# A change to a kernel

A Trainium2 kernel in raw Bass. Each change is traced through the code before it is run; then its result is given, and at the end why.

## The inputs

From the reference program:

~~~python
kernel_name = 'mk_gnn_ffn_d2_gnn_r16_f707b8'
~~~

The reference program's inputs, by name, type and shape:

~~~text
x: float32 [3125, 256]
src: int32 [100000]
dst: int32 [100000]
edge_attr_64: float32 [100000, 64]
L0_gnn_W1: float32 [320, 512]
L0_gnn_b1: float32 [512]
L0_gnn_W2: float32 [512, 256]
L0_gnn_b2: float32 [256]
L0_ffn_gate_w: float32 [256, 16]
L0_ffn_gate_b: float32 [16]
L0_ffn_w1: float32 [16, 256, 512]
L0_ffn_w2: float32 [16, 256, 512]
L0_ffn_w3: float32 [16, 512, 256]
L1_gnn_W: float32 [256, 256]
L1_gnn_b: float32 [256]
L1_ffn_attention_mask: float32 [8, 1, 1, 256]
L1_ffn_wr: float32 [256, 1]
L1_ffn_br: float32 [1]
L1_ffn_w1: float32 [256, 1024]
L1_ffn_b1: float32 [1024]
L1_ffn_w2: float32 [1024, 256]
L1_ffn_b2: float32 [256]
~~~

## The kernel

This version passes the check below. Parts that the changes do not touch are left out, as marked.

~~~python
from contextlib import ExitStack
import concourse.bass as bass
from concourse import mybir
ALU = mybir.AluOpType
ACT = mybir.ActivationFunctionType
AX = mybir.AxisListType
F32 = mybir.dt.float32
BF16 = mybir.dt.bfloat16
F16 = mybir.dt.float16
I32 = mybir.dt.int32
U32 = mybir.dt.uint32
STOP = 9
SPLIT, SC_L0, SC_MLP, SC_GAP, SC_MOE = 2, 1, 18, 25, 8
N = 3125
NT = 25
D = 256
NE = 100000
E0 = 782
EL = NE - 127 * E0
EC = 784
GE = 1024
NG = 98
NQ = NG + NT - 1
LASTROW = (NE - GE) // 8
PADS = NG * GE - NE
RA = 6
NX = 16
HID = 512
NS = 64
SC = 1024
NV = 26
VW = NV * 128
NA = NT * 128 * VW
PADNODE = 4095
KEEP = 1561
LNEPS = 1e-5
class Token:
    def __init__(self, sem, val):
        self.sem, self.val = sem, val
class Queues:
    def __init__(self, sems):
        self.sems = sems
        self.count = {e: 0 for e in sems}
        self.todo = {e: [] for e in ("sp", "act", "pool", "dve", "pe")}
        self.dcount = {}
        self.last = {}
    def put(self, eng, fn, *after, sig=True, chain=None):
        if chain is None:
            chain = eng == "dve"
        after = [a for a in after if a is not None]
        if chain and self.count[eng]:
            after.append(Token(self.sems[eng], self.count[eng]))
        if sig:
            self.count[eng] += 1
        self.todo[eng].append((fn, after, (self.sems[eng], 1) if sig else None))
        return Token(self.sems[eng], self.count[eng])
    def ahead(self, eng, fn):
        self.todo[eng].append((fn, [], None))
    def dma(self, eng, sem, fn, *after):
        after = [a for a in after if a is not None]
        self.dcount[sem.name] = self.dcount.get(sem.name, 0) + 16
        self.todo[eng].append((fn, after, (sem, 16)))
        self.last[sem.name] = Token(sem, self.dcount[sem.name])
        return self.last[sem.name]
    def landed(self):
        return list(self.last.values())
    def run(self, eng, e):
        seen = {}
        for fn, after, inc in self.todo[eng]:
            for t in after:
                if seen.get(t.sem.name, 0) < t.val:
                    e.wait_ge(t.sem, t.val)
                    seen[t.sem.name] = t.val
            ins = fn(e)
            if inc:
                ins.then_inc(*inc)
def program(nc, x, src, dst, attr, gW1, gb1, gW2, gb2, gate_w, gate_b, ew1, ew2, ew3,
            cW, cb, amask, wr, br, fw1, fb1, fw2, fb2, out):
    ctx = ExitStack()
    with ctx:
        def sb(name, shape, dt=F32):
            return ctx.enter_context(nc.sbuf_tensor(name, shape, dt))
        def sem(name):
            return ctx.enter_context(nc.semaphore(name))
        PS = [ctx.enter_context(nc.psum_tensor(f"ps{i}", [128, 512], F32)) for i in range(8)]
        q = Queues({e: sem("s_" + e) for e in ("act", "pool", "dve", "pe")})
        put, dma = q.put, q.dma
        def V(fn, *after, **k):
            return put("dve", fn, *after, **k)
        def A(fn, *after, **k):
            return put("act", fn, *after, **k)
        def P(fn, *after, **k):
            return put("pe", fn, *after, **k)
        def G(fn, *after, **k):
            return put("pool", fn, *after, **k)
        X = sb("X", [128, NT, D])
        XB = sb("XB", [128, NT, D])
        ident = sb("ident", [128, 128])
        iof = sb("iof", [128, 128])
        iop = sb("iop", [128, 1])
        tri = sb("tri", [128, 128])
        low = sb("low", [128, 128])
        ones = sb("ones", [128, 128])
# ... lines 104 to 130 left out
        HB = 24000
# ... lines 132 to 134 left out
            def __init__(self, at=0):
                self.at = at
# ... lines 137 to 153 left out
        xs_d = nc.dram_tensor("xs_scr", [NS * 128, D], F32).ap()
        ys_d = nc.dram_tensor("ys_scr", [NS * 128, D], F32).ap()
        yt_d = nc.dram_tensor("yt_scr", [NT * 128, D], F32).ap()
        a_d = nc.dram_tensor("a_scr", [NA], F16).ap()
        dp_d = nc.dram_tensor("dp_scr", [NG * GE], I32).ap()
        wt_d = nc.dram_tensor("wt_scr", [NT * 128], F32).ap()
        def bc(ap, axis, n):
            v = ap.unsqueeze(axis)
            shape = list(v.shape)
            shape[axis] = n
            return v.broadcast_to(shape)
        s_ld = [sem(f"s_ld{i}") for i in range(8)]
        ca = Cut()
        azero = ca([VW], F16)
        early = ca.at
        dsti, srci, vi, v2, s1, s2 = (ca([EC], I32) for _ in range(6))
        dstf = ca([EC])
        junk = ca([EC], BF16)
        dv = ca([128])
        vrow = ca([128])
        vall = ca([NV])
        vc = ca([NV, 128], BF16)
        big = ca([NQ, NT - 1])
        neg1 = sb("neg1", [1, PADS], I32)
        t_neg = G(lambda e: e.memset(neg1[:, :], -1))
        t_azm = G(lambda e: e.memset(azero, 0.0))
        def edges(s_, to, frm):
            k = V(lambda e: e.memset(to[:, EL:EC], PADNODE))
            dma("sp", s_, lambda e: e.dma_start(to[0:127, 0:E0], frm[0:127 * E0].rearrange("(p c) -> p c", c=E0)), k)
            return dma("sp", s_, lambda e: e.dma_start(to[127:128, 0:EL], frm[127 * E0:NE].rearrange("(p c) -> p c", c=EL)))
        t_dst = edges(s_ld[0], dsti, dst)
        t_src = edges(s_ld[1], srci, src)
# ... lines 186 to 199 left out
        for i in range(32):
            t_zero = dma("sp", s_z, lambda e, i=i: e.dma_start(
                xs_d[i * 256:(i + 1) * 256, :].rearrange("(p r) d -> p (r d)", p=128), azf), t_azm)
        t_xz = V(lambda e: e.memset(X[:, NT - 1, :], 0.0))
        s_x = sem("s_x")
        dma("act", s_x, lambda e: e.dma_start(X[:, 0:NT - 1, :], x[0:(NT - 1) * 128, :].rearrange("(t p) d -> p t d", p=128)))
        t_x = dma("act", s_x, lambda e: e.dma_start(X[0:N - (NT - 1) * 128, NT - 1, :], x[(NT - 1) * 128:N, :]), t_xz)
        row = lambda v: v.rearrange("(a n) -> a n", a=1)
        dma("act", s_ld[2], lambda e: e.dma_start(w1a[:, :], gW1[0:64, :]))
        dma("act", s_ld[2], lambda e: e.dma_start(w1b[:, :, :], gW1[64:320, :].rearrange("(k p) n -> p k n", p=128)))
        dma("act", s_ld[2], lambda e: e.dma_start(w2g[:, :, :], gW2.rearrange("(k p) n -> p k n", p=128)))
        dma("act", s_ld[2], lambda e: e.dma_start(b1g[:, :], gb1.rearrange("(c p) -> p c", p=128), allow_slow_non_contiguous=True))
        dma("act", s_ld[2], lambda e: e.dma_start(b2g[:, :], row(gb2).broadcast_to([128, D])))
# ... lines 213 to 221 left out
        t_w1 = dma("act", s_ld[3], lambda e: e.dma_start(fb2r[:, :], row(fb2).broadcast_to([128, D])))
        def iota(ap, pattern, base=0, cm=0):
            return G(lambda e: e.iota(ap, pattern=pattern, base=base, channel_multiplier=cm,
                                      allow_small_or_imprecise_dtypes=True))
        ioq = ca([NQ])
        iog = ca([NG - 1])
        ioh = ca([NT - 1])
        io16 = sb("io16", [128, NX])
        io25 = sb("io25", [128, NT])
        iob25 = sb("iob25", [128, NT], BF16)
        iob8 = sb("iob8", [128, 128, 8], BF16)
        io64 = sb("io64", [128, NS])
        iota(iof[:, :], [[1, 128]])
        iota(iop[:, :], [[0, 1]], cm=1)
        iota(ioq, [[1, NQ]])
        iota(iog, [[GE, NG - 1]], base=GE)
        iota(ioh, [[1, NT - 1]], base=1)
        iota(io16[:, :], [[1, NX]])
        iota(io25[:, :], [[128, NT]])
        iota(iob25[:, :], [[1, NT]])
        iota(iob8[:, :, :], [[1, 128], [0, 8]])
        t_io = iota(io64[:, :], [[1, NS]])
        V(lambda e: e.memset(ones[:, :], 1.0))
        V(lambda e: e.memset(epsc[:, :], LNEPS))
        V(lambda e: e.tensor_scalar(ident[:, :], iof[:, :], iop[:, 0:1], None, ALU.is_equal), t_io)
        V(lambda e: e.tensor_scalar(tri[:, :], iof[:, :], iop[:, 0:1], None, ALU.is_gt))
        V(lambda e: e.tensor_scalar(low[:, :], iof[:, :], iop[:, 0:1], None, ALU.is_lt))
        t_cst = V(lambda e: e.tensor_scalar(padc[:, :], iop[:, :], float(N - (NT - 1) * 128), None, ALU.is_ge))
        cur = [keyA, keyB]
        slo = sb("slo", [128, EC], BF16)
        shi = sb("shi", [128, EC], BF16)
        acnt = sb("acnt", [128, EC], F16)
        vidx = sb("vidx", [128, NV], U32)
        def stage(kbit, jbit):
            a, b = cur
            j = 1 << jbit
            if kbit >= 10:
                va = a[:, :].rearrange("p (m two j) -> p m two j", two=2, j=j)
                vb = b[:, :].rearrange("p (m two j) -> p m two j", two=2, j=j)
                V(lambda e: e.tensor_tensor(vb[:, :, 0, :], va[:, :, 0, :], va[:, :, 1, :], ALU.min))
                V(lambda e: e.tensor_tensor(vb[:, :, 1, :], va[:, :, 0, :], va[:, :, 1, :], ALU.max), chain=False)
            else:
                k = 1 << kbit
                va = a[:, :].rearrange("p (g up m two j) -> p g up m two j", up=2, two=2, j=j, m=k // (2 * j))
                vb = b[:, :].rearrange("p (g up m two j) -> p g up m two j", up=2, two=2, j=j, m=k // (2 * j))
                ops = [(0, 0, ALU.min), (0, 1, ALU.max), (1, 0, ALU.max), (1, 1, ALU.min)]
                for i, (up, w, op) in enumerate(ops):
                    V(lambda e, up=up, w=w, op=op: e.tensor_tensor(
                        vb[:, :, up, :, w, :], va[:, :, up, :, 0, :], va[:, :, up, :, 1, :], op), chain=(i == 0))
            cur.reverse()
# ... lines 272 to 275 left out
        V(lambda e: e.tensor_scalar(s2, srci, 127, None, ALU.bitwise_and), chain=False)
        V(lambda e: e.tensor_scalar(v2, vi, 127, None, ALU.bitwise_and), chain=False)
        V(lambda e: e.tensor_scalar(vi, vi, 7, None, ALU.logical_shift_right))
        V(lambda e: e.scalar_tensor_tensor(key, s1, float(128 * VW), s2, ALU.mult, ALU.add))
        V(lambda e: e.scalar_tensor_tensor(key, v2, float(VW), key, ALU.mult, ALU.add))
        V(lambda e: e.scalar_tensor_tensor(key, vi, 128.0, key, ALU.mult, ALU.add))
        V(lambda e: e.tensor_copy(slo[:, :], s2))
        t_sk = V(lambda e: e.tensor_copy(shi[:, :], s1))
        for kbit in range(1, 11):
            for jbit in range(kbit - 1, -1, -1):
                stage(kbit, jbit)
        srt, same = cur
        V(lambda e: e.memset(same[:, 0:1], 0.0))
        V(lambda e: e.tensor_tensor(same[:, 1:EC + 1], srt[:, 1:EC + 1], srt[:, 0:EC], ALU.is_equal))
        V(lambda e: e.tensor_tensor_scan(acnt[:, :], same[:, 0:EC], ones[:, 0:1].broadcast_to([128, EC]), 0.0,
                                         ALU.mult, ALU.add))
        aidx = srt[:, 0:EC].bitcast(U32)
        t_idx = V(lambda e: e.scalar_tensor_tensor(aidx, same[:, 1:EC + 1], float(1 << 24), srt[:, 0:EC],
                                                   ALU.mult, ALU.add))
        s_A = [sem(f"s_A{i}") for i in range(4)]
        t_A = [None] * 4
        done = [0]
        def scatter(n):
            for c in range(done[0], min(done[0] + n, E0)):
                t_A[c % 4] = dma("pool", s_A[c % 4], lambda e, c=c: e.indirect_dma_start(
                    a_d.rearrange("(a b) -> a b", b=1), bass.IndirectOffsetOnAxis(ap=aidx[:, c:c + 1], axis=0),
                    acnt[:, c:c + 1], None, bounds_check=NA - 1, oob_is_err=False), t_idx, t_az)
            done[0] = min(done[0] + n, E0)
        t_v = iota(vall, [[128, NV]], cm=1)
        V(lambda e: e.tensor_copy(dv[:, 0:1], dsti[:, 0:1]))
        V(lambda e: e.tensor_tensor(dv[:, 0:1], dv[:, 0:1], iop[:, :], ALU.add))
        k = V(lambda e: e.tensor_scalar(dv, ident[:, :], dv[:, 0:1], None, ALU.mult))
        k = P(lambda e: e.matmul(PS[6][:, 0:128], ones[:, :], dv, start=True, stop=True), k)
        V(lambda e: e.tensor_copy(vrow, PS[6][:, 0:128]), k)
        V(lambda e: e.tensor_tensor(vc, bc(vall, 2, 128), bc(vrow, 1, NV), ALU.is_ge), t_v)
        V(lambda e: e.tensor_reduce(dv[:, 0:NV], vc, AX.X, ALU.add))
        V(lambda e: e.tensor_tensor(vall, vall, dv[:, 0:NV], ALU.subtract))
        V(lambda e: e.tensor_scalar(vall, vall, 1.0, 0.0, ALU.add, ALU.max))
        t_vidx = V(lambda e: e.tensor_scalar(vidx[:, :], vall, float(N - 1), None, ALU.min))
        cntp = ca([NT - 1])
        sta = ca([NT - 1])
        S = ca([NT])
        hq = ca([NQ])
# ... lines 319 to 325 left out
        Df = ca([GE])
        drel = ca([NQ, 8], BF16)
        tmp = ca([NQ])
        V(lambda e: e.tensor_copy(dstf, dsti), t_dst)
        for h in range(1, NT):
            t = V(lambda e, h=h: e.tensor_scalar(junk, dstf, 128.0 * h, 0.0, ALU.is_lt, ALU.add,
                                                 accum_out=cntp[:, h - 1:h]))
        t = P(lambda e: e.matmul(PS[3][:, 0:NT - 1], ones[:, :], cntp, start=True, stop=True), t)
        V(lambda e: e.tensor_copy(sta, PS[3][:, 0:NT - 1]), t)
        fl = big.rearrange("p a b -> p (a b)")[:, 0:(NT - 1) * (NG - 1)].rearrange("p (a b) -> p a b", b=NG - 1)
        V(lambda e: e.tensor_tensor(fl, bc(sta, 2, NG - 1), bc(iog, 1, NT - 1), ALU.is_ge))
        V(lambda e: e.tensor_reduce(S[:, 1:NT], fl, AX.X, ALU.add))
        V(lambda e: e.memset(S[:, 0:1], 0.0))
        V(lambda e: e.tensor_tensor(S[:, 1:NT], S[:, 1:NT], ioh, ALU.add))
# ... lines 340 to 347 left out
        V(lambda e: e.tensor_reduce(hq, big, AX.X, ALU.add))
        V(lambda e: e.tensor_tensor(tmp, ioq, hq, ALU.subtract))
        t_goff = V(lambda e: e.tensor_scalar(goff, tmp, 128.0, float(LASTROW), ALU.mult, ALU.min))
        V(lambda e: e.tensor_tensor(keep[:, 1:NQ], hq[:, 1:NQ], hq[:, 0:NQ - 1], ALU.is_equal))
        V(lambda e: e.tensor_scalar(qlast[:, 0:NT - 1], S[:, 1:NT], -1.0, None, ALU.add))
        V(lambda e: e.memset(qlast[:, NT - 1:NT], NQ - 1))
        t_Df = V(lambda e: e.tensor_scalar(Df[0:NQ, :], Di[0:NQ, :], hp128[0:NQ, 0:1], None, ALU.subtract), t_D)
        Dr = Df[0:NQ, :].rearrange("q (p r) -> q r p", r=8)
        t_dr = []
        for hf in range(2):
            for r in range(4):
# ... lines 359 to 362 left out
        def ln_stats(t, *after):
            V(lambda e: e.bn_stats(st6[:, t, :], X[:, t, :]), *after)
            return V(lambda e: e.bn_aggr(mv[:, t, :], st6[:, t, :]))
        def ln_scale(a, b, after):
            k = A(lambda e: e.activation(rs[:, a:b], mv[:, a:b, 1], ACT.Sqrt, bias=epsc[:, 0:1]), after)
            V(lambda e: e.reciprocal(rs[:, a:b], rs[:, a:b]), k)
            return ln_shift(a, b)
        def ln_shift(a, b):
            return V(lambda e: e.scalar_tensor_tensor(nm[:, a:b], mv[:, a:b, 0], -1.0, rs[:, a:b], ALU.mult, ALU.mult))
        def ln_apply(t, dest, *after):
            return A(lambda e: e.activation(dest, X[:, t, :], ACT.Identity, bias=nm[:, t:t + 1], scale=rs[:, t:t + 1]),
                     *after)
        for t in range(NT):
            k = ln_stats(t, t_x)
        k = ln_scale(0, NT, k)
        t_xh0 = [ln_apply(t, XB[:, t, :], k) for t in range(NT)]
        ring = ca([RA, 512])
        r1 = ca([2, 512])
        lo = ca([2, 8, 65], BF16)
        oh = ca([2, 128, 8], BF16)
        store = Cut(early)([NQ, 65])
        agg = sb("agg", [128, NT, 65])
        s_ring = [sem(f"s_ring{i}") for i in range(RA)]
        attr_v = attr.rearrange("(a r) f -> a (r f)", r=8)
        for s in range(2):
            t_lo1 = V(lambda e, s=s: e.memset(lo[:, s, :, 64:65], 1.0))
        ringb = ring.bitcast(BF16).rearrange("p a (r f two) -> p a r f two", two=2, f=64)
        r1b = r1.bitcast(BF16).rearrange("p a (r f two) -> p a r f two", two=2, f=64)
        ringf = ring.rearrange("p a (r f) -> p a r f", f=64)
        r1f = r1.rearrange("p a (r f) -> p a r f", f=64)
        t_mm, t_ld, t_st, t_r1 = {}, {}, {}, {}
        def load_attr(k):
            def go(e):
                r = e.value_load(goff[0:1, k:k + 1], min_val=0, max_val=LASTROW)
                return e.dma_start(ring[:, k % RA, :], attr_v[bass.ds(r, 128), :])
            t_ld[k] = dma("sp", s_ring[k % RA], go, t_goff, t_mm.get(k - RA))
        def split_attr(k):
            s = k % 2
            on = G if k % SPLIT == 0 else V
            t_r1[k] = on(lambda e: e.tensor_tensor(r1f[:, s, :, :], ringf[:, k % RA, :, :], ringb[:, k % RA, :, :, 1],
                                                   ALU.subtract), t_ld[k], t_mm.get(k - 2), chain=False)
        for k in range(RA):
            load_attr(k)
        split_attr(0)
        for k in range(NQ):
            s, z = k % 2, PS[k % 3]
            if k + 1 < NQ:
                split_attr(k + 1)
            t1 = V(lambda e, k=k, s=s: e.tensor_tensor(oh[:, s, :, :], iob8[:, :, :], bc(drel[:, k, :], 1, 128),
                                                       ALU.is_equal), t_mm.get(k - 2), *t_dr, chain=False)
            t2 = V(lambda e, s=s: e.tensor_tensor(lo[:, s, :, 0:64], r1f[:, s, :, :], r1b[:, s, :, :, 1],
                                                  ALU.subtract), t_r1[k], t_lo1, t_mm.get(k - 2), chain=False)
            for r in range(8):
                P(lambda e, s=s, r=r, z=z: e.matmul(z[:, 0:65], oh[:, s, :, r], lo[:, s, r, :], start=(r == 0),
                                                    stop=False), t2, t1, t_st.get(k - 3), sig=False)
                P(lambda e, s=s, r=r, z=z: e.matmul(z[:, 0:64], oh[:, s, :, r], r1b[:, s, r, :, 1], start=False,
                                                    stop=False), t_r1[k], sig=False)
                t3 = P(lambda e, k=k, s=s, r=r, z=z: e.matmul(z[:, 0:64], oh[:, s, :, r], ringb[:, k % RA, r, :, 1],
                                                              start=False, stop=(r == 7)), t_ld[k], sig=(r == 7))
# ... lines 422 to 437 left out
            def pick(e, h=h):
                r = e.value_load(qlast[0:1, h:h + 1], min_val=0, max_val=NQ - 1)
                return e.tensor_copy(agg[:, h, :], store[:, bass.ds(r, 1), :].rearrange("p a b -> p (a b)"))
# ... lines 441 to 446 left out
        ca = Cut()
        CT = ca([2, 3, 512])
        HT = ca([2, 4, 512])
# ... lines 450 to 458 left out
        def background():
            t_d = {}
            t_hh, oh_tok = {}, {}
            def count(c):
                for r in range(8):
                    t_d[c] = P(lambda e, c=c, r=r: e.matmul(
                        PS[7][:, 0:NT], ohl[:, c % 4, :, r], ohh[:, (c // 2) % 3, 8 * (c % 2) + r, :],
                        start=(c == 0 and r == 0), stop=(c == EC // 8 - 1 and r == 7)),
                        oh_tok[c], t_hh[c // 2], free.get(7), sig=(r == 7))
            for c in range(EC // 8):
                c2 = c // 2
                if c % 2 == 0:
                    t_hh[c2] = V(lambda e, c2=c2: e.tensor_tensor(
                        ohh[:, c2 % 3, :, :], bc(iob25[:, :], 1, 16), bc(shi[:, 16 * c2:16 * c2 + 16], 2, NT),
                        ALU.is_equal), t_d.get(c - 5), t_l0, chain=False)
                k1 = V(lambda e, c=c, s=s: e.tensor_tensor(
                    ohl[:, c % 4, :, :], iob8[:, :, :], bc(slo[:, 8 * c:8 * c + 8], 1, 128), ALU.is_equal),
                    t_d.get(c - 4), t_l0, chain=False)
                oh_tok[c] = k1
                if c:
                    count(c - 1)
                if c % 2:
                    yield
            count(EC // 8 - 1)
            k = V(lambda e: e.tensor_copy(dinv[:, :], PS[7][:, 0:NT]), t_d[EC // 8 - 1])
            V(lambda e: e.tensor_tensor(dinv[:, NT - 1:NT], dinv[:, NT - 1:NT], padc[:, :], ALU.add))
            k = A(lambda e: e.activation(dinv[:, :], dinv[:, :], ACT.Sqrt), Token(q.sems["dve"], q.count["dve"]))
            sorted_tok["dinv"] = V(lambda e: e.reciprocal(dinv[:, :], dinv[:, :]), k)
        bg = background()
        def step_bg(n):
            for _ in range(n):
                next(bg, None)
        free = {}
        def turned(bank, tiles, src_of, parts, *after):
            n = 128 * len(tiles)
            for j, t in enumerate(tiles):
                k = P(lambda e, j=j, t=t: e.transpose(PS[bank][0:parts, j * 128:(j + 1) * 128], src_of(t), ident[:, :]),
                      free.get(bank), *after, sig=(j == len(tiles) - 1))
            return k, n
# ... lines 498 to 511 left out
        def hidden(gi):
            g, s = groups[gi], gi % 2
            n = 128 * len(g)
            for c in range(4):
# ... lines 516 to 521 left out
                          t_w0, w, t_ct[(gi, i)], sig=(i == 2))
                t_ht[(gi, c)] = A(lambda e, c=c, z=z: e.activation(HT[:, s, c, 0:n], z[:, 0:n], ACT.Relu,
                                                                   bias=b1g[:, c:c + 1]), k, t_omm.get(gi - 2))
                step_bg(1)
            t_hmm[gi] = k
        def output(gi):
            g, s = groups[gi], gi % 2
            for j, t in enumerate(g):
                z = PS[2 + 3 * (t % 2)][:, 0:256]
                for c in range(4):
                    k = P(lambda e, j=j, c=c, z=z: e.matmul(z, HT[:, s, c, j * 128:(j + 1) * 128], w2g[:, c, :],
                                                            start=(c == 0), stop=(c == 3)), t_ht[(gi, c)],
                          t_x1.get(t - 2), sig=(c == 3))
                t_x1[t] = V(lambda e, t=t, z=z: e.tensor_tensor(X[:, t, :], X[:, t, :], z, ALU.add), k, t_xb[t])
                kk = ln_stats(t)
                step_bg(1)
            t_omm[gi] = k
            kk = ln_scale(g[0], g[-1] + 1, kk)
            for t in g:
                t_xh1[t] = ln_apply(t, XB[:, t, :], t_tp[(gi, 2)], kk)
# ... lines 542 to 569 left out
        def two_best(gi):
            a, b = groups[gi][0], groups[gi][-1] + 1
            V(lambda e: e.tensor_reduce(sm[:, a:b], lg[:, a:b, :], AX.X, ALU.max))
            k = V(lambda e: e.tensor_tensor(ex[:, a:b, :], lg[:, a:b, :], bc(sm[:, a:b], 2, NX), ALU.subtract))
            k = A(lambda e: e.activation(ex[:, a:b, :], ex[:, a:b, :], ACT.Exp), k)
            V(lambda e: e.tensor_reduce(sm[:, a:b], ex[:, a:b, :], AX.X, ALU.add), k)
            V(lambda e: e.reciprocal(sm[:, a:b], sm[:, a:b]))
            V(lambda e: e.tensor_tensor(ex[:, a:b, :], ex[:, a:b, :], bc(sm[:, a:b], 2, NX), ALU.mult))
            for t in range(a, b):
                V(lambda e, t=t: e.max(mx[:, t, :], ex[:, t, :]), chain=(t == a))
            for t in range(a, b):
                V(lambda e, t=t: e.max_index(mi[:, t, :], mx[:, t, :], ex[:, t, :]), chain=(t == a))
# ... lines 582 to 597 left out
        def finish(tok):
            dma("sp", s_out, lambda e: e.dma_start(out[0:(NT - 1) * 128, :].rearrange("(t p) d -> p t d", p=128),
                                                   X[:, 0:NT - 1, :]), tok)
            return dma("sp", s_out, lambda e: e.dma_start(out[(NT - 1) * 128:N, :], X[0:N - (NT - 1) * 128, NT - 1, :]), tok)
        def stages_after():
# ... lines 603 to 605 left out
            M = ca([NT * 2, NX])
# ... lines 607 to 662 left out
            NW = 3
            W1 = ca([NW, 2, HID])
            W2 = ca([NW, 2, HID])
            W3 = Cut(3072)([NW, 4, D])
            ca = Cut(0)
            xsb = ca([2, D])
            xT = ca([2, D])
            hs = ca([HID])
            hid = ca([HID])
            hT = ca([HID])
            yb = ca([2, D])
            assert ca.at <= 3072
            s_w = [[sem(f"s_w{j}{i}") for i in range(NW)] for j in range(3)]
            s_xs = [sem(f"s_xs{i}") for i in range(2)]
            s_ys = sem("s_ys")
            v1 = ew1.rearrange("e (k p) n -> p (e k) n", p=128)
            v2 = ew2.rearrange("e (k p) n -> p (e k) n", p=128)
            v3 = ew3.rearrange("e (k p) n -> p (e k) n", p=128)
            t_wl, t_xl, tB, tA, tC, tD, tx, thid, thT, tyb, tst = ({} for _ in range(11))
            e_reg = {}
            def loads(i):
                s = i % NW
                def w(v, W, n, first):
                    def go(e):
                        if first:
                            e_reg[i] = e.value_load(ei[0:1, i:i + 1], min_val=0, max_val=NX - 1)
                        return e.dma_start(W[:, s, :, :], v[:, bass.ds(e_reg[i] * n, n), :])
                    return go
                a = dma("sp", s_w[0][s], w(v1, W1, 2, True), t_ei, t_slot, tB.get(i - NW))
                b = dma("sp", s_w[1][s], w(v2, W2, 2, False), tB.get(i - NW))
                c = dma("sp", s_w[2][s], w(v3, W3, 4, False), tD.get(i - NW))
                t_wl[i] = (a, b, c)
            def load_x(i):
                t_xl[i] = dma("sp", s_xs[i % 2], lambda e: e.dma_start(xsb[:, i % 2, :], xs_d[i * 128:(i + 1) * 128, :]),
                              t_sc, tA.get(i - 2))
            def stA(i):
                for c in range(2):
                    tA[i] = P(lambda e, c=c: e.transpose(PS[4][:, c * 128:(c + 1) * 128],
                                                         xsb[:, i % 2, c * 128:(c + 1) * 128], ident[:, :]),
                              t_xl[i], tx.get(i - 1), sig=(c == 1))
                tx[i] = A(lambda e: e.activation(xT[:, i % 2, :], PS[4][:, 0:256], ACT.Identity), tA[i], tB.get(i - 2))
            def stB(i):
                s = i % NW
                for (b, W, j) in ((0, W1, 0), (2, W2, 1)):
                    for c in range(2):
                        k = P(lambda e, b=b, W=W, c=c: e.matmul(PS[b + i % 2][:, :], xT[:, i % 2, c * 128:(c + 1) * 128],
                                                                W[:, s, c, :], start=(c == 0), stop=(c == 1)),
                              tx[i], t_wl[i][j], thid.get(i - 2), sig=(c == 1))
                    if j == 0:
                        kh = k
                tB[i] = k
                ks = A(lambda e: e.activation(hs, PS[i % 2][:, :], ACT.Silu), kh, thid.get(i - 1))
                thid[i] = V(lambda e: e.tensor_tensor(hid, hs, PS[2 + i % 2][:, :], ALU.mult), ks, k,
                            tC.get(i - 1))
            def stC(i):
                for c in range(4):
                    tC[i] = P(lambda e, c=c: e.transpose(PS[5][:, c * 128:(c + 1) * 128], hid[:, c * 128:(c + 1) * 128],
                                                         ident[:, :]), thid[i], thT.get(i - 1), sig=(c == 3))
                thT[i] = A(lambda e: e.activation(hT, PS[5][:, :], ACT.Identity), tC[i], tD.get(i - 1))
            def stD(i):
                s = i % NW
                for c in range(4):
                    tD[i] = P(lambda e, c=c: e.matmul(PS[6][:, 0:256], hT[:, c * 128:(c + 1) * 128], W3[:, s, c, :],
                                                      start=(c == 0), stop=(c == 3)), thT[i], t_wl[i][2],
                              tyb.get(i - 1), sig=(c == 3))
                tyb[i] = V(lambda e: e.tensor_copy(yb[:, i % 2, :], PS[6][:, 0:256]), tD[i], tst.get(i - 2))
                tst[i] = dma("sp", s_yb[i % 2], lambda e: e.dma_start(ys_d[i * 128:(i + 1) * 128, :], yb[:, i % 2, :]),
                             tyb[i])
            s_yb = [sem(f"s_yb{i}") for i in range(2)]
            for i in range(min(NW, NS)):
                loads(i)
            load_x(0)
            load_x(1)
            stA(0)
            for i in range(NS + 1):
                if i + 1 < NS:
                    stA(i + 1)
                if i + 2 < NS:
                    load_x(i + 2)
                if i:
                    stC(i - 1)
                if i < NS:
                    stB(i)
                if i:
# ... lines 747 to 752 left out
            RG = 16
            gr = ca([RG, D])
            s_g = [sem(f"s_g{i}") for i in range(RG)]
            t_g, t_c2 = {}, {}
            def fetch(a):
                t_g[a] = dma("pool", s_g[a % RG], lambda e: e.indirect_dma_start(
                    gr[:, a % RG, :], None, ys_d, bass.IndirectOffsetOnAxis(ap=gidx[:, a:a + 1], axis=0)),
                    tst[NS - 1], tst[NS - 2], t_c2.get(a - RG), tD[NS - 1])
            for a in range(RG):
                fetch(a)
            for t in range(NT):
                for j in range(2):
                    a = 2 * t + j
                    t_c2[a] = V(lambda e, t=t, j=j, a=a: e.scalar_tensor_tensor(
                        X[:, t, :], gr[:, a % RG, :], top[:, t, j:j + 1], X[:, t, :], ALU.mult, ALU.add), t_g[a])
                    if a + RG < NT * 2:
                        fetch(a + RG)
                kk = ln_stats(t)
# ... lines 771 to 784 left out
            NAB = 3
# ... lines 786 to 797 left out
            def load_a(t):
                t_ab[t] = dma("sp", s_ab[t % NAB], lambda e: e.dma_start(
                    ab[:, t % NAB, :], a_d[t * 128 * VW:(t + 1) * 128 * VW].rearrange("(p c) -> p c", c=VW)),
                    *t_A, tD[NS - 1], t_ap.get(t - NAB))
            def apply(t):
                z = PS[5 + t % 2][:, 0:256]
                for j in range(NV):
                    lhs = ab[:, t % NAB, j * 128:(j + 1) * 128]
                    for i, (rhs, tok) in enumerate(((yhb[:, j, :, 1], t_yv[j]), (yrb[:, j, :, 1], t_yr[j]),
                                                    (yl[:, j, :], t_yl[j]))):
                        last_ = j == NV - 1 and i == 2
                        t_ap[t] = P(lambda e, lhs=lhs, rhs=rhs, z=z, i=i, j=j, last_=last_: e.matmul(
                            z, lhs, rhs, start=(i + j == 0), stop=last_), t_ab[t], tok, t_ev.get(t - 2), sig=last_)
                t_ev[t] = V(lambda e: e.tensor_tensor(XB[:, t, :], XB[:, t, :], z, ALU.add), t_ap[t], t_yt)
                if t + NAB < NT:
                    load_a(t + NAB)
# ... lines 814 to 854 left out
            def turn3(gi):
                g, s = groups[gi], gi % 2
                n = 128 * len(g)
                for c in range(2):
                    for j, t in enumerate(g):
                        kk = P(lambda e, c=c, j=j, t=t: e.transpose(PS[c][:, j * 128:(j + 1) * 128],
                                                                    XB[:, t, c * 128:(c + 1) * 128], ident[:, :]),
                               t_k3[gi], t_c1[(len(groups) - 1, c)], t_xt.get((gi - 1, c)), sig=(j == len(g) - 1))
                    t_xt[(gi, c)] = A(lambda e, c=c: e.activation(XT3[:, s, c, 0:n], PS[c][:, 0:n], ACT.Identity), kk,
                                      t_hm.get(gi - 2))
# ... lines 865 to 911 left out
            def rank(t):
                if t:
                    V(lambda e: e.tensor_scalar(junk2[:, 0:t * 128], wrf[:, 0:t * 128], wm[:, t:t + 1], 0.0, ALU.is_ge, ALU.add,
                                                accum_out=ra[:, 0, t:t + 1]), k)
                V(lambda e: e.tensor_scalar(junk2[:, t * 128:NT * 128], wrf[:, t * 128:NT * 128], wm[:, t:t + 1], 0.0,
                                            ALU.is_gt, ALU.add, accum_out=ra[:, 1, t:t + 1]), k)
                V(lambda e: e.scalar_tensor_tensor(junk2[:, 0:128], wrow[:, t, :], wm[:, t:t + 1], low[:, :], ALU.is_equal,
                                                   ALU.mult, accum_out=ra[:, 2, t:t + 1]))
# ... lines 920 to 939 left out
        def _(e):
            q.run("sp", e)
            for t in q.landed():
                e.wait_ge(t.sem, t.val)
        @block.gpsimd
        def _(e):
            q.run("pool", e)
        @block.scalar
        def _(e):
            q.run("act", e)
        @block.vector
        def _(e):
            q.run("dve", e)
        @block.tensor
        def _(e):
            q.run("pe", e)
_INS = ["x", "src", "dst", "edge_attr_64", "L0_gnn_W1", "L0_gnn_b1", "L0_gnn_W2", "L0_gnn_b2", "L0_ffn_gate_w",
        "L0_ffn_gate_b", "L0_ffn_w1", "L0_ffn_w2", "L0_ffn_w3", "L1_gnn_W", "L1_gnn_b", "L1_ffn_attention_mask",
        "L1_ffn_wr", "L1_ffn_br", "L1_ffn_w1", "L1_ffn_b1", "L1_ffn_w2", "L1_ffn_b2"]
_OUTS = [((3125, 256), "float32")]
def kernel(**inputs):
# ... lines 961 to 966 left out
    for name in _INS:
        a = _np.ascontiguousarray(inputs[name])
        arrays[f"in_{name}_dram"] = a
        args.append(nc.dram_tensor(f"in_{name}_dram", a.shape, _mybir.dt.from_np(a.dtype), kind="ExternalInput").ap())
    for i, (shape, dtype) in enumerate(_OUTS):
        args.append(nc.dram_tensor(f"out_{i}_dram", shape, _mybir.dt.from_np(_np.dtype(dtype)), kind="ExternalOutput").ap())
# ... lines 973 to 976 left out
~~~

## The check

Each version is built for the chip and then run in the instruction-level simulator with its race detector on. The run must end, and the outputs must be finite and agree with the reference within bounds. A version can fail by a data race, a semaphore race, a deadlock, NaN or inf, wrong values, a read of memory that it has not written, or a refusal by the build. The simulator fills memory that was never written with NaN and refuses most reads of bytes that still belong to an earlier tile.

## Change 1, to the kernel above

~~~diff
--- before.py
+++ after.py
@@ -167,12 +167,7 @@
         azero = ca([VW], F16)
         early = ca.at
         dsti, srci, vi, v2, s1, s2 = (ca([EC], I32) for _ in range(6))
-        dstf = ca([EC])
         junk = ca([EC], BF16)
-        dv = ca([128])
-        vrow = ca([128])
-        vall = ca([NV])
-        vc = ca([NV, 128], BF16)
         big = ca([NQ, NT - 1])
         neg1 = sb("neg1", [1, PADS], I32)
         t_neg = G(lambda e: e.memset(neg1[:, :], -1))
@@ -201,8 +196,10 @@
             t_zero = dma("sp", s_z, lambda e, i=i: e.dma_start(
                 xs_d[i * 256:(i + 1) * 256, :].rearrange("(p r) d -> p (r d)", p=128), azf), t_azm)
         t_xz = V(lambda e: e.memset(X[:, NT - 1, :], 0.0))
+        t_edges = [t_dst, t_src]
         s_x = sem("s_x")
-        dma("act", s_x, lambda e: e.dma_start(X[:, 0:NT - 1, :], x[0:(NT - 1) * 128, :].rearrange("(t p) d -> p t d", p=128)))
+        dma("act", s_x, lambda e: e.dma_start(X[:, 0:NT - 1, :], x[0:(NT - 1) * 128, :].rearrange("(t p) d -> p t d", p=128)),
+            *t_edges)
         t_x = dma("act", s_x, lambda e: e.dma_start(X[0:N - (NT - 1) * 128, NT - 1, :], x[(NT - 1) * 128:N, :]), t_xz)
         row = lambda v: v.rearrange("(a n) -> a n", a=1)
         dma("act", s_ld[2], lambda e: e.dma_start(w1a[:, :], gW1[0:64, :]))
@@ -226,6 +223,7 @@
         ioq = ca([NQ])
         iog = ca([NG - 1])
         ioh = ca([NT - 1])
+        ios = ca([NT - 1])
         io16 = sb("io16", [128, NX])
         io25 = sb("io25", [128, NT])
         iob25 = sb("iob25", [128, NT], BF16)
@@ -236,6 +234,7 @@
         iota(ioq, [[1, NQ]])
         iota(iog, [[GE, NG - 1]], base=GE)
         iota(ioh, [[1, NT - 1]], base=1)
+        iota(ios, [[-256, NT - 1]], base=-255)
         iota(io16[:, :], [[1, NX]])
         iota(io25[:, :], [[128, NT]])
         iota(iob25[:, :], [[1, NT]])
@@ -248,6 +247,7 @@
         V(lambda e: e.tensor_scalar(low[:, :], iof[:, :], iop[:, 0:1], None, ALU.is_lt))
         t_cst = V(lambda e: e.tensor_scalar(padc[:, :], iop[:, :], float(N - (NT - 1) * 128), None, ALU.is_ge))
         cur = [keyA, keyB]
+        v0 = sb("v0", [128, 1])
         slo = sb("slo", [128, EC], BF16)
         shi = sb("shi", [128, EC], BF16)
         acnt = sb("acnt", [128, EC], F16)
@@ -279,39 +279,14 @@
         V(lambda e: e.scalar_tensor_tensor(key, s1, float(128 * VW), s2, ALU.mult, ALU.add))
         V(lambda e: e.scalar_tensor_tensor(key, v2, float(VW), key, ALU.mult, ALU.add))
         V(lambda e: e.scalar_tensor_tensor(key, vi, 128.0, key, ALU.mult, ALU.add))
+        V(lambda e: e.tensor_tensor(v0[:, :], dsti[:, 0:1], iop[:, :], ALU.add), chain=False)
         V(lambda e: e.tensor_copy(slo[:, :], s2))
         t_sk = V(lambda e: e.tensor_copy(shi[:, :], s1))
-        for kbit in range(1, 11):
-            for jbit in range(kbit - 1, -1, -1):
-                stage(kbit, jbit)
-        srt, same = cur
-        V(lambda e: e.memset(same[:, 0:1], 0.0))
-        V(lambda e: e.tensor_tensor(same[:, 1:EC + 1], srt[:, 1:EC + 1], srt[:, 0:EC], ALU.is_equal))
-        V(lambda e: e.tensor_tensor_scan(acnt[:, :], same[:, 0:EC], ones[:, 0:1].broadcast_to([128, EC]), 0.0,
-                                         ALU.mult, ALU.add))
-        aidx = srt[:, 0:EC].bitcast(U32)
-        t_idx = V(lambda e: e.scalar_tensor_tensor(aidx, same[:, 1:EC + 1], float(1 << 24), srt[:, 0:EC],
-                                                   ALU.mult, ALU.add))
-        s_A = [sem(f"s_A{i}") for i in range(4)]
-        t_A = [None] * 4
-        done = [0]
-        def scatter(n):
-            for c in range(done[0], min(done[0] + n, E0)):
-                t_A[c % 4] = dma("pool", s_A[c % 4], lambda e, c=c: e.indirect_dma_start(
-                    a_d.rearrange("(a b) -> a b", b=1), bass.IndirectOffsetOnAxis(ap=aidx[:, c:c + 1], axis=0),
-                    acnt[:, c:c + 1], None, bounds_check=NA - 1, oob_is_err=False), t_idx, t_az)
-            done[0] = min(done[0] + n, E0)
-        t_v = iota(vall, [[128, NV]], cm=1)
-        V(lambda e: e.tensor_copy(dv[:, 0:1], dsti[:, 0:1]))
-        V(lambda e: e.tensor_tensor(dv[:, 0:1], dv[:, 0:1], iop[:, :], ALU.add))
-        k = V(lambda e: e.tensor_scalar(dv, ident[:, :], dv[:, 0:1], None, ALU.mult))
-        k = P(lambda e: e.matmul(PS[6][:, 0:128], ones[:, :], dv, start=True, stop=True), k)
-        V(lambda e: e.tensor_copy(vrow, PS[6][:, 0:128]), k)
-        V(lambda e: e.tensor_tensor(vc, bc(vall, 2, 128), bc(vrow, 1, NV), ALU.is_ge), t_v)
-        V(lambda e: e.tensor_reduce(dv[:, 0:NV], vc, AX.X, ALU.add))
-        V(lambda e: e.tensor_tensor(vall, vall, dv[:, 0:NV], ALU.subtract))
-        V(lambda e: e.tensor_scalar(vall, vall, 1.0, 0.0, ALU.add, ALU.max))
-        t_vidx = V(lambda e: e.tensor_scalar(vidx[:, :], vall, float(N - 1), None, ALU.min))
+        def sort_rows(a, b):
+            for kbit in range(a, b):
+                for jbit in range(kbit - 1, -1, -1):
+                    stage(kbit, jbit)
+        sort_rows(1, 10)
         cntp = ca([NT - 1])
         sta = ca([NT - 1])
         S = ca([NT])
@@ -326,12 +301,11 @@
         Df = ca([GE])
         drel = ca([NQ, 8], BF16)
         tmp = ca([NQ])
-        V(lambda e: e.tensor_copy(dstf, dsti), t_dst)
         for h in range(1, NT):
-            t = V(lambda e, h=h: e.tensor_scalar(junk, dstf, 128.0 * h, 0.0, ALU.is_lt, ALU.add,
-                                                 accum_out=cntp[:, h - 1:h]))
+            t = A(lambda e, h=h: e.activation(junk, dsti, ACT.Sign, bias=ios[:, h - 1:h], scale=2.0,
+                                              accum_out=cntp[:, h - 1:h]), t_dst, t_io, chain=True)
         t = P(lambda e: e.matmul(PS[3][:, 0:NT - 1], ones[:, :], cntp, start=True, stop=True), t)
-        V(lambda e: e.tensor_copy(sta, PS[3][:, 0:NT - 1]), t)
+        V(lambda e: e.tensor_scalar(sta, PS[3][:, 0:NT - 1], -0.5, 64.0 * EC, ALU.mult, ALU.add), t)
         fl = big.rearrange("p a b -> p (a b)")[:, 0:(NT - 1) * (NG - 1)].rearrange("p (a b) -> p a b", b=NG - 1)
         V(lambda e: e.tensor_tensor(fl, bc(sta, 2, NG - 1), bc(iog, 1, NT - 1), ALU.is_ge))
         V(lambda e: e.tensor_reduce(S[:, 1:NT], fl, AX.X, ALU.add))
@@ -351,6 +325,24 @@
         V(lambda e: e.tensor_tensor(keep[:, 1:NQ], hq[:, 1:NQ], hq[:, 0:NQ - 1], ALU.is_equal))
         V(lambda e: e.tensor_scalar(qlast[:, 0:NT - 1], S[:, 1:NT], -1.0, None, ALU.add))
         V(lambda e: e.memset(qlast[:, NT - 1:NT], NQ - 1))
+        sort_rows(10, 11)
+        srt, same = cur
+        V(lambda e: e.memset(same[:, 0:1], 0.0))
+        V(lambda e: e.tensor_tensor(same[:, 1:EC + 1], srt[:, 1:EC + 1], srt[:, 0:EC], ALU.is_equal))
+        V(lambda e: e.tensor_tensor_scan(acnt[:, :], same[:, 0:EC], ones[:, 0:1].broadcast_to([128, EC]), 0.0,
+                                         ALU.mult, ALU.add))
+        aidx = srt[:, 0:EC].bitcast(U32)
+        t_idx = V(lambda e: e.scalar_tensor_tensor(aidx, same[:, 1:EC + 1], float(1 << 24), srt[:, 0:EC],
+                                                   ALU.mult, ALU.add))
+        s_A = [sem(f"s_A{i}") for i in range(4)]
+        t_A = [None] * 4
+        done = [0]
+        def scatter(n):
+            for c in range(done[0], min(done[0] + n, E0)):
+                t_A[c % 4] = dma("pool", s_A[c % 4], lambda e, c=c: e.indirect_dma_start(
+                    a_d.rearrange("(a b) -> a b", b=1), bass.IndirectOffsetOnAxis(ap=aidx[:, c:c + 1], axis=0),
+                    acnt[:, c:c + 1], None, bounds_check=NA - 1, oob_is_err=False), t_idx, t_az)
+            done[0] = min(done[0] + n, E0)
         t_Df = V(lambda e: e.tensor_scalar(Df[0:NQ, :], Di[0:NQ, :], hp128[0:NQ, 0:1], None, ALU.subtract), t_D)
         Dr = Df[0:NQ, :].rearrange("q (p r) -> q r p", r=8)
         t_dr = []
@@ -377,14 +369,15 @@
         k = ln_scale(0, NT, k)
         t_xh0 = [ln_apply(t, XB[:, t, :], k) for t in range(NT)]
         ring = ca([RA, 512])
-        r1 = ca([2, 512])
-        lo = ca([2, 8, 65], BF16)
-        oh = ca([2, 128, 8], BF16)
+        DB = 3
+        r1 = ca([DB, 512])
+        lo = ca([DB, 8, 65], BF16)
+        oh = ca([DB, 128, 8], BF16)
         store = Cut(early)([NQ, 65])
         agg = sb("agg", [128, NT, 65])
         s_ring = [sem(f"s_ring{i}") for i in range(RA)]
         attr_v = attr.rearrange("(a r) f -> a (r f)", r=8)
-        for s in range(2):
+        for s in range(DB):
             t_lo1 = V(lambda e, s=s: e.memset(lo[:, s, :, 64:65], 1.0))
         ringb = ring.bitcast(BF16).rearrange("p a (r f two) -> p a r f two", two=2, f=64)
         r1b = r1.bitcast(BF16).rearrange("p a (r f two) -> p a r f two", two=2, f=64)
@@ -397,21 +390,21 @@
                 return e.dma_start(ring[:, k % RA, :], attr_v[bass.ds(r, 128), :])
             t_ld[k] = dma("sp", s_ring[k % RA], go, t_goff, t_mm.get(k - RA))
         def split_attr(k):
-            s = k % 2
+            s = k % DB
             on = G if k % SPLIT == 0 else V
             t_r1[k] = on(lambda e: e.tensor_tensor(r1f[:, s, :, :], ringf[:, k % RA, :, :], ringb[:, k % RA, :, :, 1],
-                                                   ALU.subtract), t_ld[k], t_mm.get(k - 2), chain=False)
+                                                   ALU.subtract), t_ld[k], t_mm.get(k - DB), chain=False)
         for k in range(RA):
             load_attr(k)
         split_attr(0)
         for k in range(NQ):
-            s, z = k % 2, PS[k % 3]
+            s, z = k % DB, PS[k % 3]
             if k + 1 < NQ:
                 split_attr(k + 1)
             t1 = V(lambda e, k=k, s=s: e.tensor_tensor(oh[:, s, :, :], iob8[:, :, :], bc(drel[:, k, :], 1, 128),
-                                                       ALU.is_equal), t_mm.get(k - 2), *t_dr, chain=False)
+                                                       ALU.is_equal), t_mm.get(k - DB), *t_dr, chain=False)
             t2 = V(lambda e, s=s: e.tensor_tensor(lo[:, s, :, 0:64], r1f[:, s, :, :], r1b[:, s, :, :, 1],
-                                                  ALU.subtract), t_r1[k], t_lo1, t_mm.get(k - 2), chain=False)
+                                                  ALU.subtract), t_r1[k], t_lo1, t_mm.get(k - DB), chain=False)
             for r in range(8):
                 P(lambda e, s=s, r=r, z=z: e.matmul(z[:, 0:65], oh[:, s, :, r], lo[:, s, r, :], start=(r == 0),
                                                     stop=False), t2, t1, t_st.get(k - 3), sig=False)
@@ -475,10 +468,11 @@
                     ohl[:, c % 4, :, :], iob8[:, :, :], bc(slo[:, 8 * c:8 * c + 8], 1, 128), ALU.is_equal),
                     t_d.get(c - 4), t_l0, chain=False)
                 oh_tok[c] = k1
-                if c:
-                    count(c - 1)
+                if c > 1:
+                    count(c - 2)
                 if c % 2:
                     yield
+            count(EC // 8 - 2)
             count(EC // 8 - 1)
             k = V(lambda e: e.tensor_copy(dinv[:, :], PS[7][:, 0:NT]), t_d[EC // 8 - 1])
             V(lambda e: e.tensor_tensor(dinv[:, NT - 1:NT], dinv[:, NT - 1:NT], padc[:, :], ALU.add))
@@ -522,7 +516,7 @@
                           t_w0, w, t_ct[(gi, i)], sig=(i == 2))
                 t_ht[(gi, c)] = A(lambda e, c=c, z=z: e.activation(HT[:, s, c, 0:n], z[:, 0:n], ACT.Relu,
                                                                    bias=b1g[:, c:c + 1]), k, t_omm.get(gi - 2))
-                step_bg(1)
+                step_bg(2)
             t_hmm[gi] = k
         def output(gi):
             g, s = groups[gi], gi % 2
@@ -534,7 +528,6 @@
                           t_x1.get(t - 2), sig=(c == 3))
                 t_x1[t] = V(lambda e, t=t, z=z: e.tensor_tensor(X[:, t, :], X[:, t, :], z, ALU.add), k, t_xb[t])
                 kk = ln_stats(t)
-                step_bg(1)
             t_omm[gi] = k
             kk = ln_scale(g[0], g[-1] + 1, kk)
             for t in g:
@@ -663,17 +656,17 @@
             NW = 3
             W1 = ca([NW, 2, HID])
             W2 = ca([NW, 2, HID])
+            yb = ca([4, D])
             W3 = Cut(3072)([NW, 4, D])
             ca = Cut(0)
-            xsb = ca([2, D])
+            xsb = ca([4, D])
             xT = ca([2, D])
             hs = ca([HID])
             hid = ca([HID])
             hT = ca([HID])
-            yb = ca([2, D])
             assert ca.at <= 3072
             s_w = [[sem(f"s_w{j}{i}") for i in range(NW)] for j in range(3)]
-            s_xs = [sem(f"s_xs{i}") for i in range(2)]
+            s_xs = [sem(f"s_xs{i}") for i in range(4)]
             s_ys = sem("s_ys")
             v1 = ew1.rearrange("e (k p) n -> p (e k) n", p=128)
             v2 = ew2.rearrange("e (k p) n -> p (e k) n", p=128)
@@ -693,12 +686,12 @@
                 c = dma("sp", s_w[2][s], w(v3, W3, 4, False), tD.get(i - NW))
                 t_wl[i] = (a, b, c)
             def load_x(i):
-                t_xl[i] = dma("sp", s_xs[i % 2], lambda e: e.dma_start(xsb[:, i % 2, :], xs_d[i * 128:(i + 1) * 128, :]),
-                              t_sc, tA.get(i - 2))
+                t_xl[i] = dma("sp", s_xs[i % 4], lambda e: e.dma_start(xsb[:, i % 4, :], xs_d[i * 128:(i + 1) * 128, :]),
+                              t_sc, tA.get(i - 4))
             def stA(i):
                 for c in range(2):
                     tA[i] = P(lambda e, c=c: e.transpose(PS[4][:, c * 128:(c + 1) * 128],
-                                                         xsb[:, i % 2, c * 128:(c + 1) * 128], ident[:, :]),
+                                                         xsb[:, i % 4, c * 128:(c + 1) * 128], ident[:, :]),
                               t_xl[i], tx.get(i - 1), sig=(c == 1))
                 tx[i] = A(lambda e: e.activation(xT[:, i % 2, :], PS[4][:, 0:256], ACT.Identity), tA[i], tB.get(i - 2))
             def stB(i):
@@ -725,20 +718,20 @@
                     tD[i] = P(lambda e, c=c: e.matmul(PS[6][:, 0:256], hT[:, c * 128:(c + 1) * 128], W3[:, s, c, :],
                                                       start=(c == 0), stop=(c == 3)), thT[i], t_wl[i][2],
                               tyb.get(i - 1), sig=(c == 3))
-                tyb[i] = V(lambda e: e.tensor_copy(yb[:, i % 2, :], PS[6][:, 0:256]), tD[i], tst.get(i - 2))
-                tst[i] = dma("sp", s_yb[i % 2], lambda e: e.dma_start(ys_d[i * 128:(i + 1) * 128, :], yb[:, i % 2, :]),
+                tyb[i] = V(lambda e: e.tensor_copy(yb[:, i % 4, :], PS[6][:, 0:256]), tD[i], tst.get(i - 4))
+                tst[i] = dma("sp", s_yb[i % 4], lambda e: e.dma_start(ys_d[i * 128:(i + 1) * 128, :], yb[:, i % 4, :]),
                              tyb[i])
-            s_yb = [sem(f"s_yb{i}") for i in range(2)]
+            s_yb = [sem(f"s_yb{i}") for i in range(4)]
             for i in range(min(NW, NS)):
                 loads(i)
-            load_x(0)
-            load_x(1)
+            for i in range(4):
+                load_x(i)
             stA(0)
             for i in range(NS + 1):
                 if i + 1 < NS:
                     stA(i + 1)
-                if i + 2 < NS:
-                    load_x(i + 2)
+                if i + 4 < NS:
+                    load_x(i + 4)
                 if i:
                     stC(i - 1)
                 if i < NS:
@@ -757,9 +750,23 @@
             def fetch(a):
                 t_g[a] = dma("pool", s_g[a % RG], lambda e: e.indirect_dma_start(
                     gr[:, a % RG, :], None, ys_d, bass.IndirectOffsetOnAxis(ap=gidx[:, a:a + 1], axis=0)),
-                    tst[NS - 1], tst[NS - 2], t_c2.get(a - RG), tD[NS - 1])
+                    tst[NS - 1], tst[NS - 2], tst[NS - 3], tst[NS - 4], t_c2.get(a - RG), tD[NS - 1])
             for a in range(RG):
                 fetch(a)
+            dv = ca([128])
+            vrow = ca([128])
+            vall = ca([NV])
+            vc = ca([NV, 128], BF16)
+            t_v = G(lambda e: e.iota(vall, pattern=[[128, NV]], base=0, channel_multiplier=1,
+                                     allow_small_or_imprecise_dtypes=True), tD[NS - 1])
+            k = V(lambda e: e.tensor_scalar(dv, ident[:, :], v0[:, 0:1], None, ALU.mult), tD[NS - 1])
+            k = P(lambda e: e.matmul(PS[6][:, 0:128], ones[:, :], dv, start=True, stop=True), k, tyb[NS - 1])
+            V(lambda e: e.tensor_copy(vrow, PS[6][:, 0:128]), k)
+            V(lambda e: e.tensor_tensor(vc, bc(vall, 2, 128), bc(vrow, 1, NV), ALU.is_ge), t_v)
+            V(lambda e: e.tensor_reduce(dv[:, 0:NV], vc, AX.X, ALU.add))
+            V(lambda e: e.tensor_tensor(vall, vall, dv[:, 0:NV], ALU.subtract))
+            V(lambda e: e.tensor_scalar(vall, vall, 1.0, 0.0, ALU.add, ALU.max))
+            t_vidx = V(lambda e: e.tensor_scalar(vidx[:, :], vall, float(N - 1), None, ALU.min))
             for t in range(NT):
                 for j in range(2):
                     a = 2 * t + j
~~~

### Trace

1. Hunks in order:
- `dstf` and the `dv`/`vrow`/`vall`/`vc` cuts leave the early area.
- The first `x` load gains `*t_edges`.
- `ios` is added to the cuts and iotas, and `v0` is added in SBUF.
- The sort is split as `sort_rows(1, 10)` and `sort_rows(10, 11)`, and the `aidx`/`scatter` definitions move down.
- The counts go from V compares to ACT `Sign`.
- `r1`, `lo` and `oh` get `DB = 3` slots.
- `count` lags by two, and `step_bg(2)` is called in `hidden` with none in `output`.
- `xsb` and `yb` get four slots, and `s_xs` and `s_yb` four semaphores.
- The `vidx` computation moves behind the first 16 fetches, using PS[6].

2. Can any new wait form a cycle? `put` and `dma` take tokens of instructions already queued, so emission order satisfies every wait. The new `*t_edges` names DMAs queued on SP, behind only a V memset. `chain=True` on ACT names the previous ACT count. None of the printed additions waits on anything emitted later.

3. Are the counts right? `ios` column h-1 holds -255 - 256(h-1) = 1 - 256h. The activation gives Sign(2d + 1 - 256h), whose argument is odd and never zero. It is negative exactly when d < 128h. For h=1, d=127 gives -1 and d=128 gives +1. For h=24, d=3071 gives -1, and the pad 4095 gives +1. Per partition the sum is at most 784 in size. Over 128*784 entries, the sum is total - 2*less, so less = -0.5*sum + 64*784, which is the new `tensor_scalar`. Magnitudes reach 100352, exact in fp32.

4. Are the operands ordered and legal? `dsti` is int32 in SBUF and converted on read, the bias is a [128,1] fp32 pointer, and `cntp` is fp32. `t_dst` is the second DMA on `s_ld[0]`, value 32, so both landed. Columns 686 to 783 are memset by V, and SP waits on `k` before the first DMA, so that write is ordered too. `t_io` is the last iota's count and covers `ios`. `junk` is rewritten 24 times under the self-wait. The PE waits for the last `t`, whose chain covers all 24 columns.

5. Does `store = Cut(early)([NQ, 65])` now hit something live? It has 122*65 = 7930 words. After the cut, six 784-word buffers plus `junk` (392) make 5096, and `big` (122*24 = 2928) ends at 8024. `store` therefore stops inside `big`. `big` is last read by the `hq` reduce, ahead of `t_goff`, and a `store` value needs the matmuls of step k, which need later V work. ACT's reads of `dsti` precede the `sta` evacuation. The writer of `store` is in left-out lines, but its data depend on those matmuls.

6. Does the region overflow there? Removed: 784+128+128+26+1664 = 2730 words. Added: 24 for `ios`, 512 for `r1`, 260 for `lo`, 512 for `oh`, making 1308. The area shrinks.

7. The sort: stages 1 to 9 then 10 are the same sequence on `cur`. Each stage's first operation chains, and `srt, same = cur` comes after the last one. The `scatter` calls are in left-out lines and cannot be checked.

8. `v0` is written with `chain=False` beside the `key` operations, which touch neither `v0` nor change `dsti` or `iop`. V has already met `t_io`. The wait for `t_dst` ahead of the `vi` work is in left-out lines, so it cannot be quoted. The later read of `v0` is chained on V. The diagonal and column sum give the same values as before.

9. Three slots: k=0,1,2 need no reuse wait. At k=2, `split_attr(3)` writes slot 0 under `t_mm.get(0)`. That matmul waited for `t2` of k=0, so the V read of `r1` is finished as well. Middle k=60: `split_attr(61)` writes slot 1 and waits for 58, whose slot is 1. Last k=121 uses slot 1 and waits for 118. All three `lo[..., 64:65]` columns are memset, and `t_lo1` is the last of them. Ring reuse still waits on k-6.

10. The lagged counts: at c=4, `ohl` slot 0 waits for `t_d[0]`, queued at c=2. At c=6, `ohh` slot 0 waits for `t_d[1]`, covering counts 0 and 1. At c=97, `count(95)` runs, then 96 and 97 after the loop. Start and stop flags fall on 0 and 97. The generator yields 49 times and needs 50 calls. If the 25 tiles are grouped by four, seven groups make 7*4*2 = 56 calls, so the tail with `dinv` is emitted. `groups` is left out, but 512-wide banks fit that size.

11. `xsb`: loads 0 to 3 precede the loop. At i=0, `load_x(4)` into slot 0 waits for `tA[0]`. At i=30, `load_x(34)` in slot 2 waits for `tA[30]`. At i=59, `load_x(63)` waits for `tA[59]`. `stA(i+1)` always has its load queued. Space: 1024+512+512+512+512 = 3072, which meets the assertion. One DMA at a time owns each `s_xs`: the next waits for the transpose that waited on the previous.

12. `yb`: slot i%4 waits for `tst.get(i-4)`. The final four stores lie on four semaphores, and `fetch` names all of NS-1 to NS-4. Every `ys_d` row has landed before a gather: earlier stores on each semaphore are covered by its larger value. `yb` now sits behind `W2`. The region's total cannot be formed, because cuts are left out.

13. The moved `vidx` work: does the matmul race with bank 6? It waits for `tyb[NS - 1]`, V's last read of the bank, and it follows the last `tD` matmuls on the PE. `vrow` reads it after `k`. `apply(1)` later writes PS[6], and the indices come from `t_vidx`, which is chained after `vrow`, though the gathers using it are left out.

14. Could `dv`, `vall` or `vc` hit `yb` stores in flight? They follow `gr`, and V waits for `tD[NS - 1]`, covering the weights, `xsb`, `xT` and `hT`. The pool iota sits behind fetches whose `tst` waits the pool queue has already met, and `vc` waits for `t_v`. Only `dv` and `vrow` would lack a `tst` wait, and the start of the `gr` cut is unseen. This stays the main open point, with no printed overlap.

15. Weighing: arithmetic, slot rotations, call counts and bank reuse all close. The riskiest new access is the matmul and scratch writes in the reused MoE area, closed by `tD[NS - 1]`, `tyb[NS - 1]` and the fetches' `tst` waits. A hidden overlap of cuts, with no order between the accesses, would be a data race. The forecast is a pass.

Verdict before the run: it passes the check (chance of passing: 83 in 100).

### Result

The version failed with a data race.

~~~text
RaceCondition: Single-core race (core 0)
READ(ones) without proper synchronization with prior op WRITE(ones) which is DVE instruction #4, but this READ is only synchronized with DVE instructions through #3.
Prior Instruction I-7966 : DVE Memset wait:S[s_dve]>=3 out=[dt.float32@ones_set:[[128, 128], [1, 128]]] mode=Const constant=1065353216  update:S[s_dve]++1
Current Instruction I-12131 :  PE Matmult wait:S[s_act]>=24 out=[dt.float32@ps3_set:[[512, 128], [1, 24]]] in=[dt.float32@arena_set+9955:[[24000, 128], [1, 24]], dt.float32@ones_set:[[128, 128], [1, 128]]] start_tensor_calc=True stop_tensor_calc=True tile_size=(128, 128) tile_position=(0, 0)  update:S[s_pe]++1
~~~

## Trying a fix

The message sets the PE matmul into `ps3` against DVE instruction #4, the memset of `ones`. PE has only `s_act>=24`, which covers DVE through #3. The two `edges` memsets and `t_xz` are DVE #1 to #3; #4 is `ones`. Before the change the 24 counts ran on V, so the matmul's token `t` came after `ones` in V's chain. The `A(... ACT.Sign ...)` loop makes `t` an ACT count. Its `t_dst` and `t_io` do not cover `ones`, and the earlier `PS[6]` matmul, which also waited for V, has moved behind the MoE. A repair can make PE wait for a V token at or after that memset. `t_cst` is one, is chained, and leaves the counts on ACT. The moved `PS[6]` matmul already waits for a late V token.

~~~diff
--- before.py
+++ after.py
@@ -305,5 +305,5 @@
             t = A(lambda e, h=h: e.activation(junk, dsti, ACT.Sign, bias=ios[:, h - 1:h], scale=2.0,
                                               accum_out=cntp[:, h - 1:h]), t_dst, t_io, chain=True)
-        t = P(lambda e: e.matmul(PS[3][:, 0:NT - 1], ones[:, :], cntp, start=True, stop=True), t)
+        t = P(lambda e: e.matmul(PS[3][:, 0:NT - 1], ones[:, :], cntp, start=True, stop=True), t, t_cst)
         V(lambda e: e.tensor_scalar(sta, PS[3][:, 0:NT - 1], -0.5, 64.0 * EC, ALU.mult, ALU.add), t)
         fl = big.rearrange("p a b -> p (a b)")[:, 0:(NT - 1) * (NG - 1)].rearrange("p (a b) -> p a b", b=NG - 1)
~~~

`t_cst` is queued on V before this matmul and depends on nothing from PE, so the wait adds no cycle. V's chain from the `ones` memset to `padc` orders the full operand. ACT's count 24 still covers `cntp`. No space or count changes. The remaining risk is a second fault behind this early one, likely in the moved `vidx` scratch, whose neighbours in the arena are cut in left-out lines. Chance of passing: 77 in 100.

The patched version passed the check.

The run confirms that the missing `ones` wait was the fault and that none it hid fails this check; the patched version was not run on a chip. The patch cures it. `t_cst` also covers the five V instructions up to `padc`, slightly more order than `ones` needs, but the counts stay on ACT. The message settles that the two `edges` memsets and `t_xz` are DVE #1 to #3: the memset of `ones` waits for `s_dve>=3`, and those three printed instructions already make up that count. No other printed place needs mending.

## Why change 1 failed

`Queues.run` emits only waits for the tokens that it is given. A read of another engine's data therefore needs, for each operand, a wait that covers the writer, either its own or an earlier one on the same engine.

The Trainium skill's page "Trainium Architecture — The Big Picture" says engines run in parallel and are ordered only by semaphores, so a chip has the same missing order. The memset of `ones` is early on V and 24 activations come before the matmul, so stale data are unlikely there but not excluded; this was not run.

The trace in hindsight. Step 4 went wrong. It settled the matmul with "The PE waits for the last `t`, whose chain covers all 24 columns", which is true of `cntp` only. The other operand in `e.matmul(PS[3][:, 0:NT - 1], ones[:, :], cntp, ...)` was never asked about. It was assumed that replacing V by A left the remaining protection in place.

Step 13 examined the `PS[6]` matmul in its new place for bank 6, not for what its departure exposed. Step 2 looked for cycles among new waits and not for order lost with old ones.

The recounts hold: 8024 against 7930 words, 2730 against 1308, and 3072. The overlap that step 14 left open did not appear in the check.

To carry over. When a producer moves to another engine, check every operand of its consumer, constants included, for orderings that came only through the old engine's chained token or through an earlier wait on the consumer's engine that was removed or moved.
